# Start-up schedule of the degree matmuls, adjacency scaling and layer-norm statistics across TensorE, ScalarE and VectorE

A Trainium2 kernel in raw Bass, reviewed for correctness before it was run.

## The reference

~~~python
import numpy as np
import jax
import jax.numpy as jnp
def _softmax(x, axis=-1):
    return jax.nn.softmax(x, axis=axis)
def _gelu(x):
    return jax.nn.gelu(x, approximate=True)
def _silu(x):
    return jax.nn.silu(x)
def _sigmoid(x):
    return jax.nn.sigmoid(x)
def _layernorm(x, axis=-1, eps=1e-05):
    m = jnp.mean(x, axis=axis, keepdims=True)
    v = jnp.var(x, axis=axis, keepdims=True)
    return (x - m) / jnp.sqrt(v + eps)
def _scatter_add(tgt, idx, src, axis=0):
    return tgt.at[idx].add(src)
def _segment_sum(src, seg, n):
    return jax.ops.segment_sum(src, seg, n)
kernel_name = 'mk_adj_preln_d2_adj_r2_20bb8a'
def setup_inputs(seed: int=0):
    np.random.seed(seed)
    _w = jnp.asarray
    def _rec_inputs():
        import jax
        import jax.numpy as jnp
        _gk = jax.random.key(seed)
        x = -0.0002928 + 1 * jax.random.normal(jax.random.fold_in(_gk, 1), (8, 1024, 128), jnp.float32)
        _a = jax.random.bernoulli(jax.random.fold_in(_gk, 2), 0.00195312, (1024, 1024))
        _a = jnp.logical_or(_a, jnp.swapaxes(_a, -1, -2))
        _a = jnp.logical_or(_a, jnp.eye(1024, dtype=bool))
        _af = _a.astype(jnp.float32)
        _af = _af * jax.random.uniform(jax.random.fold_in(_gk, 3), (1024, 1024), jnp.float32, 0.05, 1)
        adj = _af
        return (x, adj)
    x, adj = _rec_inputs()
    def _L0_gnn_setup():
        import jax, jax.numpy as jnp
        import numpy as np
        B, N, F_IN, F_OUT, K = (16, 1024, 128, 128, 3)
        def _scaled_laplacian(adj):
            n = adj.shape[0]
            A = adj * (1.0 - jnp.eye(n, dtype=adj.dtype))
            deg = A.sum(axis=1)
            safe = jnp.where(deg > 0, deg, 1.0)
            dinv = jnp.where(deg > 0, 1.0 / jnp.sqrt(safe), 0.0)
            return -(dinv[:, None] * A * dinv[None, :])
        key = jax.random.key(seed)
        k1, k2, k3, _ = jax.random.split(key, 4)
        x = jax.random.normal(k1, (B, N, F_IN), dtype=jnp.float32)
        adj = jax.random.uniform(k2, (N, N), dtype=jnp.float32)
        Ws = jax.random.normal(k3, (K, F_IN, F_OUT), dtype=jnp.float32) / np.float32(np.sqrt(F_IN))
        bias = jnp.zeros((F_OUT,), dtype=jnp.float32)
        return {'x': x, 'adj': adj, 'Ws': Ws, 'bias': bias}
    _L0_gnn_all = _L0_gnn_setup()
    _L0_gnn_in = {k: v for k, v in _L0_gnn_all.items() if k in ('Ws', 'bias')}
    del _L0_gnn_all
    def _L1_gnn_setup():
        import jax, jax.numpy as jnp
        import numpy as np
        from jax import lax
        CONV_ORDER = 3
        def _chebyshev(adj, x, order):
            def step(carry, _):
                nxt = jnp.einsum('ij,bjc->bic', adj, carry)
                return (nxt, nxt)
            _, xs = lax.scan(step, x, None, length=order)
            return jnp.moveaxis(xs, 0, -1)
        key = jax.random.key(seed)
        k1, k2, k3, k4 = jax.random.split(key, 4)
        B, E, C_in, C_out, K, n_adjs = (8, 2048, 128, 128, CONV_ORDER, 2)
        x_1 = jax.random.normal(k1, (B, E, C_in), dtype=jnp.float32)
        adj0 = jax.random.normal(k2, (E, E), dtype=jnp.float32) / np.sqrt(E)
        adj1 = jax.random.normal(k3, (E, E), dtype=jnp.float32) / np.sqrt(E)
        kdim = K * n_adjs + 1
        std = 1.414 * np.sqrt(2.0 / float((C_in + C_out) * kdim))
        weight_1 = std * jax.random.normal(k4, (C_in, C_out, kdim), dtype=jnp.float32)
        return {'x_1': x_1, 'adj0': adj0, 'adj1': adj1, 'weight_1': weight_1}
    _L1_gnn_all = _L1_gnn_setup()
    _L1_gnn_in = {k: v for k, v in _L1_gnn_all.items() if k in ('weight_1',)}
    del _L1_gnn_all
    return {'x': x, 'adj': adj, 'L0_gnn_Ws': _L0_gnn_in['Ws'], 'L0_gnn_bias': _L0_gnn_in['bias'], 'L1_gnn_weight_1': _L1_gnn_in['weight_1']}
def reference(x, adj, L0_gnn_Ws, L0_gnn_bias, L1_gnn_weight_1):
    import jax
    import jax.numpy as jnp
    def _L0_gnn_ref(x, adj, Ws, bias):
        import jax, jax.numpy as jnp
        import numpy as np
        B, N, F_IN, F_OUT, K = (16, 1024, 128, 128, 3)
        def _scaled_laplacian(adj):
            n = adj.shape[0]
            A = adj * (1.0 - jnp.eye(n, dtype=adj.dtype))
            deg = A.sum(axis=1)
            safe = jnp.where(deg > 0, deg, 1.0)
            dinv = jnp.where(deg > 0, 1.0 / jnp.sqrt(safe), 0.0)
            return -(dinv[:, None] * A * dinv[None, :])
        L = _scaled_laplacian(adj)
        Tx0 = x
        out = jnp.einsum('bnf,fo->bno', Tx0, Ws[0])
        Tx1 = jnp.einsum('mn,bnf->bmf', L, Tx0)
        out = out + jnp.einsum('bnf,fo->bno', Tx1, Ws[1])
        for k in range(2, K):
            Tx2 = 2.0 * jnp.einsum('mn,bnf->bmf', L, Tx1) - Tx0
            out = out + jnp.einsum('bnf,fo->bno', Tx2, Ws[k])
            Tx0, Tx1 = (Tx1, Tx2)
        return out + bias
    def _L1_gnn_ref(x_1, adj0, adj1, weight_1):
        import jax, jax.numpy as jnp
        import numpy as np
        from jax import lax
        CONV_ORDER = 3
        def _chebyshev(adj, x, order):
            def step(carry, _):
                nxt = jnp.einsum('ij,bjc->bic', adj, carry)
                return (nxt, nxt)
            _, xs = lax.scan(step, x, None, length=order)
            return jnp.moveaxis(xs, 0, -1)
        parts = [x_1[..., None], _chebyshev(adj0, x_1, CONV_ORDER), _chebyshev(adj1, x_1, CONV_ORDER)]
        x_all = jnp.concatenate(parts, axis=3)
        y_1 = jnp.einsum('bnik,iok->bno', x_all, weight_1)
        return y_1
    h = jnp.maximum(_layernorm(x, axis=-1), 0.0)
    x = x + _L0_gnn_ref(h, adj, L0_gnn_Ws, L0_gnn_bias)
    h = jnp.maximum(_layernorm(x, axis=-1), 0.0)
    x = x + _L1_gnn_ref(h, adj, adj, L1_gnn_weight_1)
    return x
_drawn_inputs = setup_inputs
def setup_inputs(seed=0):
    import zlib
    import numpy as np
    out = dict(_drawn_inputs(seed))
    spreads = {'L0_gnn_bias': (0.0, 0.1)}
    factors = {}
    for name, (base, spread) in spreads.items():
        noise = np.random.default_rng([zlib.crc32(name.encode()), seed]).standard_normal(out[name].shape)
        drawn = base * np.exp(spread * noise) if base else spread * noise
        out[name] = jnp.asarray(drawn.astype(out[name].dtype))
    for name, factor in factors.items():
        out[name] = (out[name] * factor).astype(out[name].dtype)
    return out
~~~

## The kernel before

This version passed the check below.

Parts that the change does not touch are left out, as marked.

~~~python
from contextlib import ExitStack
import concourse.bass as bass
from concourse import mybir
F32 = mybir.dt.float32
F16 = mybir.dt.float16
BF16 = mybir.dt.bfloat16
I32 = mybir.dt.int32
ALU = mybir.AluOpType
ACT = mybir.ActivationFunctionType
AX = mybir.AxisListType
ABSMAX = bass.bass_isa.ReduceOp.absmax
P = 128
EXPONENT = 0x7F800000
TINY = 2.0 ** -100
PART = 2.0 ** 14
H_SCALE = 2.0 ** 11
EPS = 1e-5
def build(nc, x, adj_t, w0, bias, w1, out):
    T2, _, HC = x.shape
    M = T2 // 2
    N = M * P
    F = bias.shape[0]
    HB = HC // F
    NB = [3, 4]
    DIAG = N + P
    J1 = 2 * M
    LOADS = M // 2
    EARLY = 2
    BOUND = PART / (F * 2)
    adj_pairs = adj_t.rearrange("(i k p) m -> i p k m", p=P, k=2)
    x_pairs = x.rearrange("(i k) p n -> i p k n", k=2)
    with ExitStack() as ctx:
        def sb(name, shape, dt=F32):
            return ctx.enter_context(nc.sbuf_tensor(name, shape, dt))
        def sem(name):
            return ctx.enter_context(nc.semaphore(name))
        G = sb("G", [P, 3, 2 * M, HC])
# ... lines 38 to 42 left out
        Zl = [Zt[:, 0, 1], Zt[:, 1, 1], Z2[:, 1]]
        ATh_all = sb("ATh", [P, M * DIAG], F16)
        ATl_all = sb("ATl", [P, M * DIAG], F16)
        ATh, ATl = (t[:, 0:M * N].rearrange("p (k m) -> p k m", k=M) for t in (ATh_all, ATl_all))
        ATh_diag, ATl_diag = (t[:, :].rearrange("p (k m) -> p k m", m=DIAG)[:, :, 0:P]
                              for t in (ATh_all, ATl_all))
# ... lines 49 to 69 left out
        wback = sb("wback", [P, 2])
        asum = [sb(f"asum{h}", [P, 2]) for h in range(2)]
        ascale = [sb(f"ascale{h}", [P, 2]) for h in range(2)]
        aback = sb("aback", [P, M])
        abackb = sb("abackb", [P, M], BF16)
        avec = sb("avec", [P, 2, M])
        dinv = sb("dinv", [P, M])
# ... lines 77 to 95 left out
        psA = ctx.enter_context(nc.psum_tensor("psA", [P, 2, 512], F32))
        psT = ctx.enter_context(nc.psum_tensor("psT", [P, 2, 512], F32))
        psW = ctx.enter_context(nc.psum_tensor("psW", [P, HB, 512], F32))
        deg_row = [psA[0:1, v, :] for v in range(2)]
        deg_ps = psA[:, 0, 0:M]
        adj_in = [sem(f"adj_in{u}") for u in range(2)]
        x_in = [sem(f"x_in{u}") for u in range(2)]
        names = """w_in0 w_in1 bias_in out_done consts w_combined w_max w_gmax w_scale w_hi w_lo pow2_step
            a_sum a_scale at_hi at_lo ad_copied at_masked degrees deg_copied deg_ready deg_read frow_ready dinv_step f_step f_max f_gmax
            f_scaled ln_stats ln_moments ln_var ln_sd ln_r0 ln_n1 ln_n2 ln_rstd ln_shift xn_done xT_done
            hT_hi hT_lo hw_done cols_done psW_free bias_added row_max mm_done bank_free
            hm_step half_max half_gmax scale_ready z_hi z_lo zc_lo diag_hi diag_lo""".split()
        S = {n: sem(n) for n in names}
        (w_in0, w_in1, bias_in, out_done, consts, w_combined, w_max, w_gmax, w_scale, w_hi, w_lo, pow2_step,
         a_sum, a_scale, at_hi, at_lo, ad_copied, at_masked, degrees, deg_copied, deg_ready, deg_read, frow_ready, dinv_step, f_step, f_max,
         f_gmax, f_scaled, ln_stats, ln_moments, ln_var, ln_sd, ln_r0, ln_n1, ln_n2, ln_rstd, ln_shift,
         xn_done, xT_done, hT_hi, hT_lo, hw_done, cols_done, psW_free, bias_added, row_max, mm_done,
# ... lines 113 to 120 left out
        TARGET = [1, 0, 2, 1, 0]
        SOURCE = {0: 2, 2: 1, 3: 1, 6: 2, 7: 2, 8: 1, 9: 1}
        SPLIT_NO = {0: 0, 2: 1, 3: 2, 6: 3, 7: 4, 8: 5, 9: 6}
        def tiles_split(q):
            return 0 if q == 0 else EARLY + M * (SPLIT_NO[q] - 1)
        def parts_from_psum(tiles):
            return 2 * (tiles - EARLY)
        block = ctx.enter_context(nc.Block())
        @block.sync
        def _(sp):
# ... lines 131 to 138 left out
            load_adj(0)
            sp.dma_start(w0_in[:, :, :], w0.rearrange("k i o -> i k o")).then_inc(w_in0, 16)
            load_x(0)
            load_adj(1)
# ... lines 143 to 147 left out
            for i in range(3, 2 * LOADS):
                load_x(i)
            sp.dma_start(w1_in[:, :, :], w1.rearrange("k i o -> i k o")).then_inc(w_in1, 16)
            with sp.Fori(0, 2 * M) as t:
                sp.wait_ge(bank_free, t + 8 * M + 3)
# ... lines 153 to 155 left out
        def _(pool):
# ... lines 157 to 175 left out
            def mask(k, copies):
                pool.wait_ge(ad_copied, copies)
                pool.nop(nofuse=True)
                for at in (ATh_diag, ATl_diag):
                    last = nc.gpsimd.tensor_tensor(at[:, k, :], at[:, k, :], offdiag[:, :], ALU.mult)
                last.then_inc(at_masked, 1)
            high, low = (ATh_diag, ADh, at_hi), (ATl_diag, ADl, at_lo)
            with pool.Fori(0, M - 2) as k:
# ... lines 184 to 205 left out
        def _(act):
            def deviation(call, v):
                act.wait_ge(ln_var, call + 1)
                nc.scalar.activation(sd[:, v, :], var[:, v, :], ACT.Sqrt).then_inc(ln_sd, 1)
            def normalise(tiles):
                for t, u in tiles:
                    for b in range(HB):
                        last = nc.scalar.activation(xn[u][:, b * F:(b + 1) * F], tile(0, t)[:, b * F:(b + 1) * F],
                                                    ACT.Identity, scale=rstd[:, u, b:b + 1], bias=shift[:, u, b:b + 1])
                    last.then_inc(xn_done, 1)
            def transposed_hi(j, u):
                act.wait_ge(xT_done, j + 1)
                nc.scalar.activation(hTh[u][:, :], psT[:, u, :], ACT.Relu).then_inc(hT_hi, 1)
            def columns(j, t, layer, z=None, m=None, halves=(0, 1)):
                k = NB[layer] - 1
                addends = slice(F, (k if z is not None else k + 1) * F)
                for e in halves:
                    act.wait_ge(hw_done, 2 * j + e + 1)
                    if z is not None:
                        nc.scalar.activation(two_batches(Zh[z][:, m, :], e), psW[:, 2 * e:2 * e + 2, k * F:(k + 1) * F],
                                             ACT.Copy, scale=zw[:, layer, bass.ds(m, 1)])
                    ps = psW[:, 2 * e:2 * e + 2, addends].rearrange("p b (k f) -> p k b f", f=F)
                    to = G[:, 1:1 + ps.shape[1], t, 2 * e * F:2 * (e + 1) * F].rearrange("p k (b f) -> p k b f", f=F)
                    nc.scalar.activation(to, ps, ACT.Copy, scale=wback[:, layer:layer + 1]).then_inc(cols_done, 1)
            def weights_hi(layer):
                act.wait_ge(w_scale, layer + 1)
                nc.scalar.activation(Wh[layer][:, :], wcat[layer][:, 0:NB[layer], :].rearrange("p k o -> p (k o)"),
                                     ACT.Copy, scale=wscale[:, layer:layer + 1]).then_inc(w_hi, 1)
            def split_hi_tile(q, m):
                c = q % 2
                scale = zscale0[:, :] if q == 0 else zscale[:, c, :]
                nc.scalar.activation(Zh[q % 3][:, m, :], tile(SOURCE[q], m + c * M), ACT.Copy,
                                     scale=scale[:, bass.ds(m, 1)]).then_inc(z_hi, 1)
            def split_hi(q):
                act.wait_ge(scale_ready, SPLIT_NO[q] + 1)
                with act.Fori(0, M) as m:
                    split_hi_tile(q, m)
            def column_sums(r):
                act.wait_ge(adj_in[r % 2], 16 * (r // 2 + 1))
                for v in range(2):
                    last = nc.scalar.activation(junk[v], stage[r % 2][:, v, :], ACT.Abs, accum_out=asum[r % 2][:, v:v + 1])
                last.then_inc(a_sum, 1)
            def adjacency_hi(r):
                act.wait_ge(a_scale, r + 1)
                for v in range(2):
                    nc.scalar.activation(ATh[:, 2 * r + v, :], stage[r % 2][:, v, :], ACT.Copy,
                                         scale=ascale[r % 2][:, v:v + 1]).then_inc(at_hi, 1)
            act.wait_ge(bank_free, 2)
            nc.scalar.activation(first_root[:, :], avec[:, 1, 0:1], ACT.Sqrt)
            column_sums(0)
            adjacency_hi(0)
            column_sums(1)
            adjacency_hi(1)
            deviation(0, slice(0, 2))
            act.wait_ge(ln_shift, 1)
            normalise([(0, 0)])
            column_sums(2)
            normalise([(1, 1)])
            adjacency_hi(2)
            weights_hi(0)
            transposed_hi(0, 0)
            column_sums(3)
            transposed_hi(1, 1)
            deviation(1, slice(0, 2))
            adjacency_hi(3)
            act.wait_ge(ln_shift, 2)
            normalise([(2, 0), (3, 1)])
            deviation(2, slice(0, 2))
            for r in range(1, 2 * LOADS + 1):
                def finish(v):
                    t = 2 * (r - 1) + v
                    z, m = (t // M, t % M) if t >= EARLY else (None, None)
                    columns(t, t, 0, z, m)
                def transposed(v):
                    if r < 2 * LOADS:
                        transposed_hi(2 * r + v, v)
                def normalise_next(v):
                    if r < 2 * LOADS - 1:
                        if v == 0:
                            act.wait_ge(ln_shift, r + 2)
                        normalise([(2 * (r + 1) + v, v)])
                if r == 2:
                    act.wait_ge(scale_ready, 1)
                    for m in range(EARLY):
                        split_hi_tile(0, m)
                    act.wait_ge(f_scaled, 1)
                finish(0)
                if r == 1:
                    act.wait_ge(degrees, LOADS)
                    nc.scalar.copy(deg_sb[0:1, 512:2 * 512], deg_row[1]).then_inc(deg_copied, 1)
                transposed(0)
                normalise_next(0)
                if r == 1:
                    act.wait_ge(dinv_step, 1)
                    nc.scalar.activation(root[:, :], root_in[:, :], ACT.Sqrt).then_inc(dinv_step, 1)
                finish(1)
                transposed(1)
                normalise_next(1)
                if r < 2 * LOADS - 2:
                    deviation(r + 2, slice(0, 2))
            weights_hi(1)
            split_hi(2)
            def follow(c, m, u, last=False):
                j = m - 1 + J1 + c * M
                finished = (j, m - 1 + c * M, 1, (4 + c) % 3, m - 1)
                transposed_hi(j, 1 - u)
                deviation(j + 1 - J1 + 2 * LOADS, u)
                columns(*finished, halves=(0,))
                act.wait_ge(ln_shift, j + 1 - J1 + 2 * LOADS + 1)
                normalise([(m + c * M, u)])
                if c == 1 and last:
                    act.wait_ge(mm_done, 4 * M)
                    nc.scalar.copy(ATh_diag, ADh[:, :, :]).then_inc(diag_hi, 1)
                columns(*finished, halves=(1,))
                if c == 0 and not last:
                    split_hi_tile(3, m + 1)
            for c in range(2):
                if c == 0:
                    deviation(2 * LOADS, 0)
                    act.wait_ge(ln_shift, 2 * LOADS + 1)
                    normalise([(0, 0)])
                    act.wait_ge(f_scaled, 3)
                    act.wait_ge(scale_ready, SPLIT_NO[3] + 1)
                    for m in range(2):
                        split_hi_tile(3, m)
                else:
                    transposed_hi(J1 + M - 1, 1)
                    deviation(2 * LOADS + M, 0)
                    columns(J1 + M - 1, M - 1, 1, 1, M - 1)
                    act.wait_ge(ln_shift, 2 * LOADS + M + 1)
                    normalise([(M, 0)])
                with act.Fori(0, LOADS - 1) as i:
                    follow(c, 2 * i + 1, 1)
                    follow(c, 2 * i + 2, 0)
                follow(c, M - 1, 1, last=True)
            transposed_hi(J1 + 2 * M - 1, 1)
            columns(J1 + 2 * M - 1, 2 * M - 1, 1, 2, M - 1)
            for q in (6, 7, 8, 9):
                split_hi(q)
        @block.tensor
        def _(pe):
            def products(q, m, bank, ks, first=0, final=M - 1):
                zh, zl = Zh[q % 3], Zl[q % 3]
                for k in ks:
                    for a, z in ((ATh, zh), (ATh, zl), (ATl, zh)):
                        last = nc.tensor.matmul(psA[:, bank, :], a[:, k, bass.ts(m, P)], z[:, k, :],
                                                start=(k == first and z is zh and a is ATh),
                                                stop=(k == final and a is ATl))
                if ks[-1] == final:
                    last.then_inc(mm_done, 1)
            def chain_transpose(j, u):
                pe.wait_ge(xn_done, j + 1)
                pe.wait_ge(hT_lo, j + 1)
                for b in range(HB):
                    last = nc.tensor.transpose(psT[:, u, b * F:(b + 1) * F], xn[u][:, b * F:(b + 1) * F], ident[:, :])
                last.then_inc(xT_done, 1)
            def chain_weights(j, u, layer):
                pe.wait_ge(hT_hi, j + 1)
                n = NB[layer] * F
                for e in range(2):
                    pe.wait_ge(psW_free, 2 * j + e + 1)
                    for b in (2 * e, 2 * e + 1):
                        for w in (Wh, Wl):
                            nc.tensor.matmul(psW[:, b, 0:n], hTh[u][:, b * F:(b + 1) * F], w[layer][:, :],
                                             start=(w is Wh), stop=False)
                    pe.wait_ge(hT_lo, j + 3)
                    for b in (2 * e, 2 * e + 1):
                        last = nc.tensor.matmul(psW[:, b, 0:n], hTl[u][:, b * F:(b + 1) * F], Wh[layer][:, :],
                                                start=False, stop=True)
                    last.then_inc(hw_done, 1)
            def slot(q, m, bank):
                pe.wait_ge(bank_free, m + q * M + 1)
                products(q, m, bank, range(M))
            def slot_with_chain(q, m, bank, j, u, last_tile=None):
                pe.wait_ge(bank_free, m + q * M + 1)
                products(q, m, bank, range(M - 2))
                chain_transpose(j, u)
                products(q, m, bank, range(M - 2, M - 1))
                if last_tile is not None:
                    pe.wait_ge(z_lo, last_tile)
                products(q, m, bank, range(M - 1, M))
                chain_weights(j, u, 1)
            pe.wait_ge(consts, 5)
            def pair_transpose(r):
                for v in range(2):
                    chain_transpose(2 * r + v, v)
            def pair_degrees(r):
                for k in (2 * r, 2 * r + 1):
                    pe.wait_ge(at_masked, k + 1)
                    for a in (ATh, ATl):
                        for n in range(2):
                            last = nc.tensor.matmul(deg_row[n], abackb[:, k:k + 1], a[:, k, n * 512:(n + 1) * 512],
                                                    start=(k == 0 and a is ATh), stop=(k == M - 1 and a is ATl))
                last.then_inc(degrees, 1)
            def first_slots(k):
                if k < EARLY:
                    pe.wait_ge(z_lo, k + 1)
                else:
                    pe.wait_ge(zc_lo, parts_from_psum(k + 1))
                for m in range(2):
                    products(0, m, m, range(k, k + 1))
            pair_degrees(0)
            pair_transpose(0)
            pair_degrees(1)
            pe.wait_ge(w_lo, 1)
            chain_weights(0, 0, 0)
            pair_degrees(2)
            pair_transpose(1)
            pair_degrees(3)
            pe.wait_ge(deg_copied, 2)
            for m in range(M):
                last = nc.tensor.matmul(deg_ps[:, m:m + 1], deg_sb[0:1, m * P:(m + 1) * P], one[0:1, :], start=True, stop=True)
            last.then_inc(deg_ready, 1)
            chain_weights(1, 1, 0)
            chain_weights(2, 0, 0)
            pe.wait_ge(deg_read, 3)
            pe.wait_ge(bank_free, 2)
            for r in range(2, LOADS + 1):
                pair_transpose(r)
                if r == 2:
                    for k in range(EARLY):
                        first_slots(k)
                chain_weights(2 * r - 1, 1, 0)
                first_slots(2 * r - 2)
                chain_weights(2 * r, 0, 0)
                if r < LOADS:
                    first_slots(2 * r - 1)
            for m in range(2, LOADS + 2):
                r = LOADS - 1 + m
                if r < 2 * LOADS:
                    pair_transpose(r)
                if m == 2:
                    first_slots(M - 1)
                pe.wait_ge(bank_free, m + 1)
                products(0, m, m % 2, range(M // 2))
                chain_weights(2 * r - 1, 1, 0)
                products(0, m, m % 2, range(M // 2, M))
                if r < 2 * LOADS:
                    chain_weights(2 * r, 0, 0)
            for m in range(LOADS + 2, M):
                slot(0, m, m % 2)
            pe.wait_ge(zc_lo, parts_from_psum(2 * M))
            with pe.Fori(0, LOADS) as i:
# ... lines 449 to 451 left out
            for c in range(2):
                q = 2 + c
                z_all = tiles_split(q) + M
                if c == 0:
                    pe.wait_ge(z_lo, z_all)
                    slot(q, 0, 0)
                    slot(q, 1, 1)
                    chain_transpose(J1, 0)
                    pe.wait_ge(bank_free, 2 + q * M + 1)
                    products(q, 2, 0, range(2))
                    chain_weights(J1, 0, 1)
                    products(q, 2, 0, range(2, M - 2))
                    chain_transpose(J1 + 1, 1)
                    products(q, 2, 0, range(M - 2, M))
                    chain_weights(J1 + 1, 1, 1)
                else:
                    pe.wait_ge(z_lo, z_all - 1)
                    slot_with_chain(q, 0, 0, J1 + M - 1, 1, last_tile=z_all)
                    slot_with_chain(q, 1, 1, J1 + M, 0)
                    slot_with_chain(q, 2, 0, J1 + M + 1, 1)
                with pe.Fori(1, LOADS - 1) as i:
                    for u in (1, 0):
                        m = 2 * i + (1 if u else 2)
                        slot_with_chain(q, m, u, m - 1 + J1 + c * M, 1 - u)
                slot_with_chain(q, M - 1, 1, M - 2 + J1 + c * M, 0)
            pe.wait_ge(zc_lo, parts_from_psum(3 * M))
            pe.wait_ge(bank_free, 4 * M + 1)
            products(4, 0, 0, range(1, M - 1), first=1, final=0)
            chain_transpose(J1 + 2 * M - 1, 1)
            products(4, 0, 0, range(M - 1, M), first=1, final=0)
            pe.wait_ge(diag_hi, 1)
            pe.wait_ge(diag_lo, 1)
            products(4, 0, 0, range(1), first=1, final=0)
            chain_weights(J1 + 2 * M - 1, 1, 1)
            with pe.Fori(0, LOADS - 1) as i:
                for u in (1, 0):
                    slot(4, 2 * i + (1 if u else 2), u)
            slot(4, M - 1, 1)
            for q in range(5, 10):
                if q == 5:
                    pe.wait_ge(zc_lo, parts_from_psum(4 * M))
                else:
                    pe.wait_ge(z_lo, tiles_split(q) + M)
                with pe.Fori(0, LOADS) as i:
                    for u in range(2):
                        slot(q, 2 * i + u, u)
        @block.vector
        def _(dve):
            def powers(src, n, w, call):
                t = pw[:, n, :]
                nc.vector.tensor_scalar(t[:, 0:w], src, TINY, None, ALU.max).then_inc(pow2_step, 1)
                dve.wait_ge(pow2_step, 3 * call + 1)
                nc.vector.tensor_scalar(t[:, 2:2 + w].bitcast(I32), t[:, 0:w].bitcast(I32), EXPONENT, None,
                                        ALU.bitwise_and).then_inc(pow2_step, 1)
                dve.wait_ge(pow2_step, 3 * call + 2)
                nc.vector.reciprocal(t[:, 4:4 + w], t[:, 2:2 + w]).then_inc(pow2_step, 1)
                dve.wait_ge(pow2_step, 3 * call + 3)
                return t[:, 2:2 + w], t[:, 4:4 + w]
            CALL = {"w0": 2, "f0": 1 + LOADS, "w1": 2 + LOADS, 2: 3 + LOADS, "f1": 4 + LOADS,
                    3: 5 + LOADS, 6: 6 + LOADS, 7: 7 + LOADS, 8: 8 + LOADS, 9: 9 + LOADS}
            SLOT_OF_PW = {k: n for n, k in enumerate(["a0", "a1", *CALL])}
            def weights_cat(layer):
                return wcat[layer][:, 0:NB[layer], :].rearrange("p k o -> p (k o)")
            def weights_maximum(layer):
                dve.wait_ge(w_combined, 2 * layer + 1)
                if layer == 0:
                    dve.wait_ge(w_combined, 2)
                nc.vector.tensor_reduce(wmax[:, layer:layer + 1], weights_cat(layer), AX.X, ALU.max,
                                        apply_absolute_value=True).then_inc(w_max, 1)
            def weights_scale(layer):
                dve.wait_ge(w_gmax, layer + 1)
                p, rp = powers(wgmax[:, layer:layer + 1], SLOT_OF_PW[f"w{layer}"], 1, CALL[f"w{layer}"])
                nc.vector.tensor_scalar(wback[:, layer:layer + 1], p, 1.0 / (PART * H_SCALE), None, ALU.mult)
                nc.vector.tensor_scalar(wscale[:, layer:layer + 1], rp, PART, None, ALU.mult).then_inc(w_scale, 1)
            def weights_lo(layer):
                dve.wait_ge(w_scale, layer + 1)
                dve.wait_ge(w_hi, layer + 1)
                nc.vector.scalar_tensor_tensor(Wl[layer][:, :], weights_cat(layer), wscale[:, layer:layer + 1],
                                               Wh[layer][:, :], ALU.mult, ALU.subtract).then_inc(w_lo, 1)
            def statistics(call, tiles, v):
                dve.nop(nofuse=True)
                for t, u in tiles:
                    for b in range(HB):
                        last = nc.vector.bn_stats(bn6[:, u, b, :], tile(0, t)[:, b * F:(b + 1) * F])
                last.then_inc(ln_stats, 1)
                dve.wait_ge(ln_stats, call + 1)
                dve.nop(nofuse=True)
                for t, u in tiles:
                    for b in range(HB):
                        last = nc.vector.bn_aggr(moments[:, u, b, :], bn6[:, u, b, :])
                last.then_inc(ln_moments, 1)
                dve.wait_ge(ln_moments, call + 1)
                nc.vector.tensor_scalar(var[:, v, :], moments[:, v, :, 1], EPS, None, ALU.add).then_inc(ln_var, 1)
# ... lines 545 to 562 left out
            def first_columns(j, t, layer, z=None, m=None, halves=(0, 1)):
                for e in halves:
                    dve.wait_ge(cols_done, 2 * j + e + 1)
                    if z is not None:
                        k = NB[layer] - 1
                        nc.vector.scalar_tensor_tensor(two_batches(Zl[z][:, m, :], e),
# ... lines 569 to 576 left out
            def evacuate(q, m, bank):
                p, c = q // 2, q % 2
                g = m + q * M
                t = tile(TARGET[p], m + c * M)
                back = alpha0[:, p // 2, :] if p in (0, 2) else alpha[:, c, :]
                dve.wait_ge(mm_done, g + 1)
                nc.vector.scalar_tensor_tensor(t, psA[:, bank, :], back[:, bass.ds(m, 1)], t,
# ... lines 584 to 595 left out
            def half_scale(q):
                c, layer, n = q % 2, int(q >= 4), SPLIT_NO[q]
                dve.wait_ge(half_gmax, n)
                pq, rp = powers(hgmax[:, c:c + 1], SLOT_OF_PW[q], 1, CALL[q])
                nc.vector.tensor_scalar(zscale[:, c, :], frow[:, layer, :], rp, PART, ALU.mult,
                                        ALU.mult).then_inc(scale_ready, 1)
                nc.vector.tensor_scalar(zback[:, c:c + 1], pq, 1.0 / PART, None, ALU.mult).then_inc(hm_step, 1)
# ... lines 603 to 605 left out
            def split_lo_tile(q, m):
                c = q % 2
                scale = zscale0[:, :] if q == 0 else zscale[:, c, :]
                dve.wait_ge(z_hi, m + tiles_split(q) + 1)
                nc.vector.scalar_tensor_tensor(Zl[q % 3][:, m, :], tile(SOURCE[q], m + c * M),
# ... lines 611 to 615 left out
            def layer_scale(layer):
                dve.wait_ge(f_gmax, layer + 1)
                wp = pw[:, SLOT_OF_PW[f"w{layer}"], :]
                pf, rpf = powers(fgmax[:, layer:layer + 1], SLOT_OF_PW[f"f{layer}"], 1, CALL[f"f{layer}"])
                f = fb[:, 2 * layer:2 * layer + 1]
                b = fb[:, 2 * layer + 1:2 * layer + 2]
# ... lines 622 to 636 left out
            def degree_factors():
                dve.wait_ge(deg_ready, 1)
                nc.vector.tensor_scalar(positive[:, :], deg_ps, 0.0, None, ALU.is_gt).then_inc(deg_read, 1)
                nc.vector.tensor_scalar(root_in[:, :], deg_ps, 0.0, None, ALU.is_le).then_inc(deg_read, 1)
                dve.wait_ge(deg_read, 2)
                nc.vector.tensor_tensor(deg[:, :], positive[:, :], deg_ps, ALU.mult).then_inc(deg_read, 1)
                dve.wait_ge(deg_read, 3)
                nc.vector.tensor_tensor(root_in[:, :], root_in[:, :], deg[:, :], ALU.add).then_inc(dinv_step, 1)
                nc.vector.tensor_tensor(pback[:, :], positive[:, :], aback[:, :], ALU.mult)
                nc.vector.tensor_copy(frow[:, 1, :], aback[:, :]).then_inc(frow_ready, 1)
                dve.wait_ge(frow_ready, 1)
                nc.vector.tensor_reduce(fmax[:, 1:2], frow[:, 1, :], AX.X, ALU.max)
                dve.wait_ge(dinv_step, 2)
                nc.vector.reciprocal(d0[:, :], root[:, :]).then_inc(dinv_step, 1)
                dve.wait_ge(dinv_step, 3)
                nc.vector.tensor_tensor(d1[:, :], d0[:, :], root_in[:, :], ALU.mult).then_inc(dinv_step, 1)
                nc.vector.tensor_tensor(dp[:, :], d0[:, :], pback[:, :], ALU.mult)
                nc.vector.tensor_tensor(positive[:, :], d0[:, :], positive[:, :], ALU.mult)
                dve.wait_ge(dinv_step, 4)
                nc.vector.scalar_tensor_tensor(d2[:, :], d1[:, :], -0.5, d0[:, :], ALU.mult, ALU.mult).then_inc(dinv_step, 1)
                dve.wait_ge(dinv_step, 5)
                nc.vector.scalar_tensor_tensor(frow[:, 0, :], d2[:, :], 1.5, dp[:, :], ALU.add, ALU.mult).then_inc(frow_ready, 1)
                nc.vector.scalar_tensor_tensor(dinv[:, :], d2[:, :], 1.5, positive[:, :], ALU.add,
                                               ALU.mult).then_inc(dinv_step, 1)
                dve.wait_ge(frow_ready, 2)
                nc.vector.tensor_reduce(fmax[:, 0:1], frow[:, 0, :], AX.X, ALU.max).then_inc(f_max, 1)
                dve.wait_ge(dinv_step, 6)
                nc.vector.tensor_scalar(avec[:, 0, :], dinv[:, :], -1.0, None, ALU.mult)
            def pair_statistics(r):
                dve.wait_ge(x_in[r % 2], 16 * (r // 2 + 1))
                statistics(r, [(2 * r, 0), (2 * r + 1, 1)], slice(0, 2))
            def column_scales(r):
                h = r % 2
                dve.wait_ge(a_sum, r + 1)
                p, rp = powers(asum[h][:, :], h, 2, r if r < 2 else r + 1)
                nc.vector.tensor_scalar(ascale[h][:, :], rp, PART, None, ALU.mult).then_inc(a_scale, 1)
                nc.vector.tensor_scalar(aback[:, 2 * r:2 * r + 2], p, 1.0 / PART, None, ALU.mult)
                nc.vector.tensor_scalar(abackb[:, 2 * r:2 * r + 2], p, 1.0 / PART, None, ALU.mult)
            def adjacency_lo(r):
                for v in range(2):
                    k = 2 * r + v
                    dve.wait_ge(at_hi, k + 1)
                    nc.vector.scalar_tensor_tensor(ATl[:, k, :], stage[r % 2][:, v, :], ascale[r % 2][:, v:v + 1],
                                                   ATh[:, k, :], ALU.mult, ALU.subtract).then_inc(at_lo, 1)
            def next_factors(n):
                if n < 2 * LOADS:
                    if n:
                        dve.wait_ge(xn_done, 2 * n)
                    factors(n, slice(0, 2))
            column_scales(0)
            weights_maximum(0)
            adjacency_lo(0)
            column_scales(1)
            pair_statistics(0)
            next_factors(0)
            adjacency_lo(1)
            weights_scale(0)
            column_scales(2)
            pair_statistics(1)
            adjacency_lo(2)
            weights_lo(0)
            transposed_lo(0, 0)
            column_scales(3)
            transposed_lo(1, 1)
            next_factors(1)
            adjacency_lo(3)
            pair_statistics(2)
            next_factors(2)
            for r in range(1, 2 * LOADS + 1):
                def finish(v):
                    t = 2 * (r - 1) + v
                    z, m = (t // M, t % M) if t >= EARLY else (None, None)
                    first_columns(t, t, 0, z, m)
                def transposed(v):
                    if r < 2 * LOADS:
                        transposed_lo(2 * r + v, v)
                if r == 1:
                    dve.wait_ge(degrees, LOADS)
                    nc.vector.tensor_copy(deg_sb[0:1, 0:512], deg_row[0]).then_inc(deg_copied, 1)
                finish(0)
                transposed(0)
                if r == LOADS + 1:
                    for m in range(2):
                        evacuate(0, m, m)
                elif r > LOADS + 1:
                    evacuate(0, r - LOADS, (r - LOADS) % 2)
                if r < 2 * LOADS - 2:
                    pair_statistics(r + 2)
                if r == 1:
                    degree_factors()
                finish(1)
                transposed(1)
                if r == 1:
                    layer_scale(0)
                    for m in range(EARLY):
                        split_lo_tile(0, m)
                next_factors(r + 2)
            dve.wait_ge(w_in1, 16)
            nc.vector.tensor_tensor(w1_in[:, 1:4, :], w1_in[:, 1:4, :], w1_in[:, 4:7, :], ALU.add).then_inc(w_combined, 1)
            weights_maximum(1)
            weights_scale(1)
            weights_lo(1)
            for m in range(LOADS + 1, M):
                evacuate(0, m, m % 2)
            half_maximum(2)
            evacuate(1, 0, 0)
            half_scale(2)
            split_lo(2, 0, M // 2)
            evacuate(1, 1, 1)
            split_lo(2, M // 2, M // 2)
            with dve.Fori(1, LOADS) as i:
                for u in range(2):
                    evacuate(1, 2 * i + u, u)
            layer_scale(1)
            half_maximum(3)
            def follow(c, m, u, last=False):
                j = m - 1 + J1 + c * M
                transposed_lo(j, 1 - u)
                evacuate(2 + c, m, u)
                dve.wait_ge(bank_free, m + (2 + c) * M + 3)
                statistics(j + 1 - J1 + 2 * LOADS, [(m + c * M, u)], u)
                factors(j + 1 - J1 + 2 * LOADS, u)
                if c == 0:
                    split_lo_tile(3, m)
                if c == 1 and last:
                    nc.vector.tensor_copy(ATl_diag, ADl[:, :, :]).then_inc(diag_lo, 1)
                first_columns(j, m - 1 + c * M, 1, (4 + c) % 3, m - 1)
            for c in range(2):
                g0 = (2 + c) * M
                if c == 0:
                    evacuate(2, 0, 0)
# ... lines 768 to 771 left out
                    split_lo_tile(3, 0)
                else:
                    transposed_lo(J1 + M - 1, 1)
                    evacuate(3, 0, 0)
# ... lines 776 to 779 left out
                with dve.Fori(0, LOADS - 1) as i:
                    follow(c, 2 * i + 1, 1)
                    follow(c, 2 * i + 2, 0)
                follow(c, M - 1, 1, last=True)
            transposed_lo(J1 + 2 * M - 1, 1)
            evacuate(4, 0, 0)
# ... lines 786 to 803 left out
_INS = ["x", "adj", "L0_gnn_Ws", "L0_gnn_bias", "L1_gnn_weight_1"]
def kernel(**inputs):
# ... lines 806 to 811 left out
    B, N, F = a["x"].shape
# ... lines 813 to 816 left out
    for name in _INS:
        v = _np.ascontiguousarray(a[name])
        arrays[f"in_{name}_dram"] = v
        args.append(nc.dram_tensor(f"in_{name}_dram", v.shape, _mybir.dt.from_np(v.dtype), kind="ExternalInput").ap())
    shape = arrays["in_x_dram"].shape
    args.append(nc.dram_tensor("out_0_dram", shape, _mybir.dt.float32, kind="ExternalOutput").ap())
# ... lines 823 to 827 left out
~~~

## The change

The change re-times the kernel's opening phase, in which adjacency splitting, node degrees and the first layer norms overlap. Degree sums go from pairs of adjacency tiles to single tiles, so TensorE can slip transposes and weight products between them, and the `degrees` semaphore counts tiles. The third adjacency block's column sums and scales move ahead of the first normalisation and the weight scale. The fourth pair's statistics move behind the degree factors, layer scale and first two operand splits, so that the critical chain runs first.

~~~diff
--- before.py
+++ after.py
@@ -256,11 +256,11 @@
             adjacency_hi(0)
             column_sums(1)
             adjacency_hi(1)
             deviation(0, slice(0, 2))
+            column_sums(2)
             act.wait_ge(ln_shift, 1)
             normalise([(0, 0)])
-            column_sums(2)
             normalise([(1, 1)])
             adjacency_hi(2)
             weights_hi(0)
             transposed_hi(0, 0)
@@ -290,9 +290,9 @@
                         split_hi_tile(0, m)
                     act.wait_ge(f_scaled, 1)
                 finish(0)
                 if r == 1:
-                    act.wait_ge(degrees, LOADS)
+                    act.wait_ge(degrees, M)
                     nc.scalar.copy(deg_sb[0:1, 512:2 * 512], deg_row[1]).then_inc(deg_copied, 1)
                 transposed(0)
                 normalise_next(0)
                 if r == 1:
@@ -388,31 +388,34 @@
             pe.wait_ge(consts, 5)
             def pair_transpose(r):
                 for v in range(2):
                     chain_transpose(2 * r + v, v)
-            def pair_degrees(r):
-                for k in (2 * r, 2 * r + 1):
-                    pe.wait_ge(at_masked, k + 1)
-                    for a in (ATh, ATl):
-                        for n in range(2):
-                            last = nc.tensor.matmul(deg_row[n], abackb[:, k:k + 1], a[:, k, n * 512:(n + 1) * 512],
-                                                    start=(k == 0 and a is ATh), stop=(k == M - 1 and a is ATl))
+            def tile_degrees(k):
+                pe.wait_ge(at_masked, k + 1)
+                for a in (ATh, ATl):
+                    for n in range(2):
+                        last = nc.tensor.matmul(deg_row[n], abackb[:, k:k + 1], a[:, k, n * 512:(n + 1) * 512],
+                                                start=(k == 0 and a is ATh), stop=(k == M - 1 and a is ATl))
                 last.then_inc(degrees, 1)
             def first_slots(k):
                 if k < EARLY:
                     pe.wait_ge(z_lo, k + 1)
                 else:
                     pe.wait_ge(zc_lo, parts_from_psum(k + 1))
                 for m in range(2):
                     products(0, m, m, range(k, k + 1))
-            pair_degrees(0)
+            for k in range(3):
+                tile_degrees(k)
             pair_transpose(0)
-            pair_degrees(1)
+            for k in range(3, M - 3):
+                tile_degrees(k)
             pe.wait_ge(w_lo, 1)
             chain_weights(0, 0, 0)
-            pair_degrees(2)
-            pair_transpose(1)
-            pair_degrees(3)
+            tile_degrees(M - 3)
+            chain_transpose(2, 0)
+            tile_degrees(M - 2)
+            chain_transpose(3, 1)
+            tile_degrees(M - 1)
             pe.wait_ge(deg_copied, 2)
             for m in range(M):
                 last = nc.tensor.matmul(deg_ps[:, m:m + 1], deg_sb[0:1, m * P:(m + 1) * P], one[0:1, :], start=True, stop=True)
             last.then_inc(deg_ready, 1)
@@ -506,9 +509,9 @@
                 dve.wait_ge(pow2_step, 3 * call + 2)
                 nc.vector.reciprocal(t[:, 4:4 + w], t[:, 2:2 + w]).then_inc(pow2_step, 1)
                 dve.wait_ge(pow2_step, 3 * call + 3)
                 return t[:, 2:2 + w], t[:, 4:4 + w]
-            CALL = {"w0": 2, "f0": 1 + LOADS, "w1": 2 + LOADS, 2: 3 + LOADS, "f1": 4 + LOADS,
+            CALL = {"w0": 3, "f0": 1 + LOADS, "w1": 2 + LOADS, 2: 3 + LOADS, "f1": 4 + LOADS,
                     3: 5 + LOADS, 6: 6 + LOADS, 7: 7 + LOADS, 8: 8 + LOADS, 9: 9 + LOADS}
             SLOT_OF_PW = {k: n for n, k in enumerate(["a0", "a1", *CALL])}
             def weights_cat(layer):
                 return wcat[layer][:, 0:NB[layer], :].rearrange("p k o -> p (k o)")
@@ -667,9 +670,9 @@
                 statistics(r, [(2 * r, 0), (2 * r + 1, 1)], slice(0, 2))
             def column_scales(r):
                 h = r % 2
                 dve.wait_ge(a_sum, r + 1)
-                p, rp = powers(asum[h][:, :], h, 2, r if r < 2 else r + 1)
+                p, rp = powers(asum[h][:, :], h, 2, r if r < LOADS - 1 else r + 1)
                 nc.vector.tensor_scalar(ascale[h][:, :], rp, PART, None, ALU.mult).then_inc(a_scale, 1)
                 nc.vector.tensor_scalar(aback[:, 2 * r:2 * r + 2], p, 1.0 / PART, None, ALU.mult)
                 nc.vector.tensor_scalar(abackb[:, 2 * r:2 * r + 2], p, 1.0 / PART, None, ALU.mult)
             def adjacency_lo(r):
@@ -689,10 +692,10 @@
             column_scales(1)
             pair_statistics(0)
             next_factors(0)
             adjacency_lo(1)
+            column_scales(2)
             weights_scale(0)
-            column_scales(2)
             pair_statistics(1)
             adjacency_lo(2)
             weights_lo(0)
             transposed_lo(0, 0)
@@ -710,18 +713,18 @@
                 def transposed(v):
                     if r < 2 * LOADS:
                         transposed_lo(2 * r + v, v)
                 if r == 1:
-                    dve.wait_ge(degrees, LOADS)
+                    dve.wait_ge(degrees, M)
                     nc.vector.tensor_copy(deg_sb[0:1, 0:512], deg_row[0]).then_inc(deg_copied, 1)
                 finish(0)
                 transposed(0)
                 if r == LOADS + 1:
                     for m in range(2):
                         evacuate(0, m, m)
                 elif r > LOADS + 1:
                     evacuate(0, r - LOADS, (r - LOADS) % 2)
-                if r < 2 * LOADS - 2:
+                if 1 < r < 2 * LOADS - 2:
                     pair_statistics(r + 2)
                 if r == 1:
                     degree_factors()
                 finish(1)
@@ -729,8 +732,9 @@
                 if r == 1:
                     layer_scale(0)
                     for m in range(EARLY):
                         split_lo_tile(0, m)
+                    pair_statistics(r + 2)
                 next_factors(r + 2)
             dve.wait_ge(w_in1, 16)
             nc.vector.tensor_tensor(w1_in[:, 1:4, :], w1_in[:, 1:4, :], w1_in[:, 4:7, :], ALU.add).then_inc(w_combined, 1)
             weights_maximum(1)
~~~

## The check

The check is the build for the chip, then a run in the instruction-level simulator with its race detector on. The run must end, and the outputs must be finite and agree with the reference within bounds. The ways it can end:

A. it passes
B. a data race: two accesses to the same memory (SBUF, PSUM or DRAM) that nothing orders, a PSUM bank conflict among them
C. a semaphore race: a wait that different increments can meet, or an increment or clear that is not ordered with a wait and can change what the wait sees
D. deadlock or hang: instructions wait on each other for ever, whether the build finds the cycle, the simulator stops, or the run times out
E. NaN or inf turns up in an output or on the way
F. wrong values: finite, but they differ from the reference by more than the check allows
G. a read of memory that was never written or still holds another tile's data, or an access out of bounds
H. the build refuses the kernel: no space, an operand or instruction that the hardware rules do not allow, or a check of the builder such as low-precision accumulation
I. the chip stops the program with an error

## The review, before the run

Sizes: M = 8, LOADS = 4, EARLY = 2, HB = 4.

**`degrees`.** `tile_degrees` increments once for each k. The calls cover 0–2, 3–4, 5, 6 and 7, each once and in order, so the total is 8. Both readers now wait for M = 8. `start` still falls only on k = 0 with ATh, and `stop` on k = 7 with ATl. The transposes and weight products in between go to psT and psW, not to psA's banks. Safe.

**PE order against producers.**
- `pair_transpose(0)` now needs `at_masked` 3. Tile 2 comes from `adjacency_lo(1)`, which VectorE runs before `transposed_lo(0, 0)`.
- Tile 4 needs `adjacency_lo(2)`, which precedes `weights_lo(0)` and depends on no later PE work.
- `chain_transpose(2, 0)` needs `xn_done` 3 and `hT_lo` 3. `chain_weights(0, 0, 0)` has already waited for that `hT_lo` value.
- Tiles 6 and 7 need `adjacency_lo(3)`, which does not depend on transpose 3.

No cycle here.

**`pow2_step`.** The VectorE calls now run a0, a1, a2, w0, a3, f0. The indices are 0, 1, 2, `"w0": 3`, r + 1 = 4, and 1 + LOADS = 5. Each call adds three, and each wait meets its own increments. Safe.

**`asum`, `ascale`, `stage`.** `column_sums(2)` reuses `asum[0]` after ScalarE has waited for `a_scale` 1, so the first read of it is over. `column_scales(2)` overwrites `ascale[0]` after `adjacency_hi(0)` (`at_hi` waited for) and after `adjacency_lo(0)`, through the wait for `a_sum` 3: `column_sums(2)` stands behind `adj_in[0]` 32, and that load behind `at_lo` 2. `adj_in[0]` at 32 still gates the new block. `abackb` is still written before the `at_lo` that leads to `at_masked`. Safe.

**Moved statistics: the place that deserves the least trust.** `ln_var` rises once per `statistics` call. Calls 0, 1 and 2 run before the VectorE loop, so it stands at 3 on entry to r = 1. Call 3 is `pair_statistics(r + 2)` at r = 1. It used to run before `degree_factors()`. It now follows

`for m in range(EARLY): split_lo_tile(0, m)`

and `split_lo_tile` starts with `dve.wait_ge(z_hi, m + tiles_split(q) + 1)`, which is `z_hi >= 1` for q = 0, m = 0.

The increments of `z_hi` come from ScalarE's `split_hi_tile`. The first of them is in ScalarE's r = 2 trip, under `act.wait_ge(scale_ready, 1)`. Before reaching that trip, ScalarE must finish r = 1, which still ends with

`if r < 2 * LOADS - 2: deviation(r + 2, slice(0, 2))`

At r = 1 this is `deviation(3)`, which executes `act.wait_ge(ln_var, 4)`. The change leaves that line where it was.

The two queues therefore hold this cycle:
- ScalarE waits for `ln_var` 4, which only VectorE's `pair_statistics(3)` gives. That call sits behind `split_lo_tile(0, 0)`.
- VectorE waits in `split_lo_tile(0, 0)` for `z_hi` 1, which only ScalarE's r = 2 `split_hi_tile(0, 0)` gives. That call sits behind `deviation(3)`.

Each engine's waits hold its own queue in program order, so neither side can pass. No other shown line raises `ln_var` or `z_hi`. A stray `ln_var` increment in the omitted lines would have let the earlier version read `var` too soon.

The engines do reach this point. `normalise_next` at r = 1 needs `ln_shift` 3, given by `next_factors(2)` before the loop. `layer_scale(0)` and `scale_ready` need the weight scale, done before the loop, the degree factors and the pool's maximum. PE then stalls as well, in `first_slots(0)` on `z_lo` 1.

In the old order VectorE ran call 3 before any wait on `z_hi`, so the chain was open. To keep the move, `deviation(3)` must follow ScalarE's two early splits, or the statistics must precede `split_lo_tile`.

**Races and numerics.** The moved work keeps its own waits. Shapes, dtypes and scales are unchanged, and no new buffer appears. No earlier conflict shows in the visible lines.

Chances: A 2%, B 1.5%, C 1%, D 94%, E 0.3%, F 0.5%, G 0.3%, H 0.3%, I 0.1%.

Forecast: D

## The result

The version deadlocked.

~~~text
DeadlockException: Deadlock detected!
simulate(): machine quiescent with 34 timeline(s) still parked — deadlock:
  core 0 I-1187: parked on DeviceAcquire { device: Engine { engine: PE, component: WAIT_STAGE }, role: OTHER, parts: DeviceParts { mask: 65535, mode: 0 } }
  core 0 I-1187: parked on SemWait { wait: SyncWait { sync_type: semaphore, id: 157, ant_name: Some("z_lo"), wait_mode: sem_ge_imm, wait_value: Some(1), wait_reg: None }, receive_overhead_ns: 29 }
  core 0 I-1188: parked on DeviceAcquire { device: Engine { engine: PE, component: WAIT_STAGE }, role: OTHER, parts: DeviceParts { mask: 65535, mode: 0 } }
  core 0 I-1189: parked on DeviceAcquire { device: Engine { engine: PE, component: WAIT_STAGE }, role: OTHER, parts: DeviceParts { mask: 65535, mode: 0 } }
  core 0 I-1190: parked on DeviceAcquire { device: Engine { engine: PE, component: WAIT_STAGE }, role: OTHER, parts: DeviceParts { mask: 65535, mode: 0 } }
  core 0 I-1191: parked on DeviceAcquire { device: Engine { engine: PE, component: WAIT_STAGE }, role: OTHER, parts: DeviceParts { mask: 65535, mode: 0 } }
  core 0 I-1192: parked on DeviceAcquire { device: Engine { engine: PE, component: WAIT_STAGE }, role: OTHER, parts: DeviceParts { mask: 65535, mode: 0 } }
  core 0 I-1194: parked on DeviceAcquire { device: Engine { engine: PE, component: WAIT_STAGE }, role: OTHER, parts: DeviceParts { mask: 65535, mode: 0 } }
  core 0 I-1195: parked on DeviceAcquire { device: Engine { engine: PE, component: WAIT_STAGE }, role: OTHER, parts: DeviceParts { mask: 65535, mode: 0 } }
  core 0 I-187: parked on SemWait { wait: SyncWait { sync_type: semaphore, id: 141, ant_name: Some("xn_done"), wait_mode: sem_ge_reg, wait_value: None, wait_reg: Some("Pool_tmp_184") }, receive_overhead_ns: 8 }
  core 0 I-295: parked on SemWait { wait: SyncWait { sync_type: semaphore, id: 134, ant_name: Some("ln_var"), wait_mode: sem_ge_imm, wait_value: Some(4), wait_reg: None }, receive_overhead_ns: 8 }
  core 0 I-297: parked on DeviceAcquire { device: Engine { engine: Activation, component: WAIT_STAGE }, role: OTHER, parts: DeviceParts { mask: 65535, mode: 0 } }
  core 0 I-298: parked on DeviceAcquire { device: Engine { engine: Activation, component: W
~~~

## The repair

A later version passed the same check. Against the failing version:

~~~diff
--- before.py
+++ after.py
@@ -282,32 +282,33 @@
                 def normalise_next(v):
                     if r < 2 * LOADS - 1:
                         if v == 0:
                             act.wait_ge(ln_shift, r + 2)
                         normalise([(2 * (r + 1) + v, v)])
                 if r == 2:
                     act.wait_ge(scale_ready, 1)
                     for m in range(EARLY):
                         split_hi_tile(0, m)
+                    deviation(3, slice(0, 2))
                     act.wait_ge(f_scaled, 1)
                 finish(0)
                 if r == 1:
                     act.wait_ge(degrees, M)
                     nc.scalar.copy(deg_sb[0:1, 512:2 * 512], deg_row[1]).then_inc(deg_copied, 1)
                 transposed(0)
                 normalise_next(0)
                 if r == 1:
                     act.wait_ge(dinv_step, 1)
                     nc.scalar.activation(root[:, :], root_in[:, :], ACT.Sqrt).then_inc(dinv_step, 1)
                 finish(1)
                 transposed(1)
                 normalise_next(1)
-                if r < 2 * LOADS - 2:
+                if 1 < r < 2 * LOADS - 2:
                     deviation(r + 2, slice(0, 2))
             weights_hi(1)
             split_hi(2)
             def follow(c, m, u, last=False):
                 j = m - 1 + J1 + c * M
                 finished = (j, m - 1 + c * M, 1, (4 + c) % 3, m - 1)
                 transposed_hi(j, 1 - u)
                 deviation(j + 1 - J1 + 2 * LOADS, u)
                 columns(*finished, halves=(0,))
~~~

## Which parts matter

Each of these was run through the same check:

- only the part of the repair at lines 291 to 291 (from `act.wait_ge(f_scaled, 1)`) of the failing version: deadlocked, as before
- only the part of the repair at lines 304 to 304 (from `if r < 2 * LOADS - 2:`) of the failing version: deadlocked, as before

## Why

The fault lies in two lines on two engines, each correct by itself. On VectorE, `pair_statistics(r + 2)` for r = 1 was moved behind the early splits, `for m in range(EARLY): split_lo_tile(0, m)`. On ScalarE, `if r < 2 * LOADS - 2: deviation(r + 2, slice(0, 2))` stayed at the end of trip r = 1.

**ScalarE, in code order.** Trip r = 1 ends with `deviation(3, ...)`, which runs `act.wait_ge(ln_var, call + 1)`, that is `ln_var >= 4`. The early splits `split_hi_tile(0, m)`, the first increments of `z_hi`, come after it, at the head of trip r = 2.

**VectorE, in code order.** Statistics calls 0, 1 and 2 run before the loop, so `ln_var` stands at 3. In trip r = 1 the order is `degree_factors()`, `finish(1)`, `transposed(1)`, `layer_scale(0)`, then `split_lo_tile(0, 0)`, then `pair_statistics(3)`. With `tiles_split(0) = 0`, `split_lo_tile(0, 0)` waits for `z_hi >= 1`. The fourth increment of `ln_var` sits behind that wait.

So ScalarE holds the increment of `z_hi` behind a wait on `ln_var`, and VectorE holds the increment of `ln_var` behind a wait on `z_hi`. In the earlier version call 3 came before `degree_factors()`, ahead of any wait on `z_hi`, and the chain was open.

**The message.** I-295 is parked on `ln_var` with value 4, which is `deviation(3)`. PE is parked on `z_lo` with value 1. That is the wait in `first_slots(0)`, reached in PE's trip r = 2 after `pair_transpose(2)`; `z_lo` would by its name follow from the stopped `split_lo_tile(0, 0)`, whose increment is among the lines left out. The pool's wait on `xn_done` uses a register and belongs to lines that are left out. The printed text breaks off before any VectorE entry, so its wait on `z_hi` is read from the code and not from the message.

**The repair.** One line adds `deviation(3, slice(0, 2))` in trip r = 2 after both early splits. The other, `if 1 < r < 2 * LOADS - 2:`, removes the call from trip r = 1. ScalarE now raises `z_hi` to 2 first. VectorE finishes both `split_lo_tile` calls and runs `pair_statistics(3)`, `ln_var` reaches 4, and `deviation(3)` can go. It still runs before ScalarE's wait for `ln_shift` 4 in `normalise_next` of that trip. This is a cure: the cycle is gone and no wait has been weakened.

Both lines are needed, and the runs show it. With the addition alone, the old call in trip r = 1 still waits for `ln_var` 4 ahead of the splits, which is the same cycle. With the condition alone, that run deadlocked too. There `deviation(3)` is never issued, so one increment of `ln_sd` is missing. Later, `normalise_next` in trip r = 2 waits for `ln_shift` 4, which `next_factors(3)` should give. That `factors` waits on `ln_sd` is likely, but its body is left out and the message of that run is not shown.

The rest of the change has nothing to do with the fault. `tile_degrees`, the waits `degrees, M`, the `CALL` numbers, and the moved `column_sums(2)` and `column_scales(2)` all stand unchanged in the version that passed.

Placing `pair_statistics(3)` between `layer_scale(0)` and the split loop would also break the cycle by the code; not run.

## On a chip

The fault would very likely hang a chip too: the semaphore waits are in the program itself, and the Trainium skill's page on PSUM describes the ScalarE and VectorE queues as strict first-in, first-out, so neither engine can step past its wait. The skill's page on debugging hangs lists an unsatisfiable set of semaphore waits among the causes of kernel hangs. No run on a chip is shown.

## The review in hindsight

The review was right in letter and in cause. The deciding step was to take the moved `pair_statistics(r + 2)`, note that it now stood behind `split_lo_tile`'s wait on `z_hi`, and then ask where the other engine raises `z_hi` and what stands before that. This led to the unmoved `deviation(r + 2, slice(0, 2))` at the end of ScalarE's trip r = 1.

Its numbers agree with the tool: `ln_var` 4 on ScalarE and `z_lo` 1 on PE. Its first remedy, that `deviation(3)` "must follow ScalarE's two early splits", is the repair that passed. Its second remedy, statistics before `split_lo_tile`, was not run. The parts it closed as safe stand unchanged in the passing version, which supports those lines.

## What to carry to other kernels

When a producer is moved later in one engine's queue, list every wait it now stands behind. For each, find the engine that raises that semaphore and read what precedes the increment there. If a wait for the value that the moved producer's increment gives is among it, the two queues are locked, so either the consumer has to come behind that increment or the producer has to go back ahead of the wait it now stands behind. When the consumer is moved, both add the new call and remove the old one: here either half alone still deadlocked.
